# A change to a kernel

A Trainium2 kernel in Tile. Each change is traced through the code before it is run; then its result is given, and at the end why.

## The inputs

From the reference program:

~~~python
kernel_name = 'mk_adj_preln_d4_adj_128_f2ca2a'
~~~

The reference program's inputs, by name, type and shape:

~~~text
x: float32 [64, 256, 128]
adj: float32 [64, 256, 256]
L0_gnn_W: float32 [128, 128]
L0_gnn_b: float32 [128]
L1_gnn_att_w: float32 [256]
L1_gnn_att_b: float32 []
L2_gnn_W1: float32 [256, 128]
L2_gnn_b1: float32 [128]
L2_gnn_g1: float32 [128]
L2_gnn_be1: float32 [128]
L2_gnn_W2: float32 [256, 128]
L2_gnn_b2: float32 [128]
L2_gnn_g2: float32 [128]
L2_gnn_be2: float32 [128]
L3_gnn_ws0: float32 [128, 128]
L3_gnn_bs0: float32 [128]
L3_gnn_wd0: float32 [128, 128]
L3_gnn_bd0: float32 [128]
L3_gnn_wn0: float32 [128, 128]
L3_gnn_bn0: float32 [128]
L3_gnn_wu0: float32 [384, 128]
L3_gnn_bu0: float32 [128]
L3_gnn_ws1: float32 [128, 128]
L3_gnn_bs1: float32 [128]
L3_gnn_wd1: float32 [128, 128]
L3_gnn_bd1: float32 [128]
L3_gnn_wn1: float32 [128, 128]
L3_gnn_bn1: float32 [128]
L3_gnn_wu1: float32 [384, 128]
L3_gnn_bu1: float32 [128]
L3_gnn_ws2: float32 [256, 128]
L3_gnn_bs2: float32 [128]
L3_gnn_wd2: float32 [256, 128]
L3_gnn_bd2: float32 [128]
L3_gnn_wn2: float32 [256, 128]
L3_gnn_bn2: float32 [128]
L3_gnn_wu2: float32 [384, 128]
L3_gnn_bu2: float32 [128]
L3_gnn_ws3: float32 [384, 128]
L3_gnn_bs3: float32 [128]
L3_gnn_wd3: float32 [384, 128]
L3_gnn_bd3: float32 [128]
L3_gnn_wn3: float32 [384, 128]
L3_gnn_bn3: float32 [128]
L3_gnn_wu3: float32 [384, 128]
L3_gnn_bu3: float32 [128]
~~~

## The kernel

This version passes the check below. Parts that the changes do not touch are left out, as marked.

~~~python
from contextlib import ExitStack
import concourse.bass as bass
import concourse.tile as tile
from concourse import mybir
from concourse._compat import with_exitstack
from concourse.masks import make_identity
F32 = mybir.dt.float32
AF = mybir.ActivationFunctionType
ALU = mybir.AluOpType
AX = mybir.AxisListType
BF16 = mybir.dt.bfloat16
FP16 = mybir.dt.float16
P = 128
N = 256
NC = N // P
D = 128
GI = 8
GS = 4
IB, NIB = 32, 8
JB, NJB = 86, 3
NQ = P // IB
NT = NIB * NJB
NF = NC * NJB
CAP = 128
TB = 4
TE = 6
MSGS = 4
LN_EPS = 1e-5
DEG_EPS = 1e-6
MIN_NORM = 1e-15
U_MAX = 1.0 - 2.0**-23
L2_EPS = 1e-12
SIG_MIN = -87.0
def in_turn(main, side):
    got, live = [None, None], [main, side]
    while any(live):
        for n in (0, 0, 1):
            if live[n] is not None:
                try:
                    next(live[n])
                except StopIteration as e:
                    got[n], live[n] = e.value, None
    return got
class Graph:
    pass
class Clock:
    WINDOW, FED = 3.4133, 0.36
    AFTER = {"vector": 0.034, "scalar": 0.034, "gpsimd": 0.07, "tensor": 0.055, "sync": 0.06}
    SETS = {AF.Exp: "natural_log_exp_and_others", AF.Ln: "natural_log_exp_and_others"}
    SETS |= {AF.Gelu: "gelu_and_others", AF.Tanh: "gelu_and_others"}
    def __init__(self, tc):
        self.tc, self.nc = tc, tc.nc
        self.free, self.written, self.read = {}, {}, {}
        self.now = self.end = 0.0
        self.set = self.first = self.kind = None
        self.window, self.fed, self.full = self.WINDOW, 0.0, True
    def __getattr__(self, name):
        return Engine(self, name, getattr(self.nc, name))
    def since(self, time):
        self.end = self.now = max(self.end, time)
    def cost(self, engine, name, begin, out, args, kw):
        def columns(x):
            n = 1
            for k in x.shape[1:]:
                n *= k
            return n
# ... lines 67 to 70 left out
            each = {"reciprocal": 0.0055, "tensor_tensor_scan": 0.002}.get(name, 0.00105)
# ... lines 72 to 111 left out
    LANDING = 2.5
# ... lines 113 to 117 left out
        after = self.AFTER[engine]
# ... lines 119 to 134 left out
    def __init__(self, clock, name, engine):
        self.clock, self.name, self.engine = clock, name, engine
    def __getattr__(self, op):
        f = getattr(self.engine, op)
        def issue(*args, **kw):
            c = self.clock
            c.first = c.first or self.name
            c.end = max(c.end, c.took(self.name, op, args, kw))
            return c.tc.keep_in_program_order(f(*args, **kw))
        return issue
class Sparse:
    def __init__(self, ctx, tc, w, most):
        self.tc, self.nc, self.w, self.most = tc, tc.nc, w, most
        self.const = ctx.enter_context(tc.tile_pool(name="const", bufs=1))
        self.setup()
        self.nc = self.clock = Clock(tc)
        self.sb = ctx.enter_context(tc.tile_pool(name="sb", bufs=2))
        psum = bass.MemoryType.PSUM
        self.free = {"ps": 5, "psm": 2, "psa": 1}
        for name, bufs in self.free.items():
            setattr(self, name, ctx.enter_context(tc.tile_pool(name=name, bufs=bufs, space=psum)))
        self.free |= {"msg": MSGS}
        self.closed = dict.fromkeys(self.free, 0.0)
    def t(self, name, shape, bufs=None, dtype=F32):
        return self.sb.tile(shape, dtype, tag=name, name=name, bufs=bufs)
    def bank(self, pool, shape=(P, NC, N)):
        yield from self.take(pool.name)
        return pool.tile(list(shape), F32, tag="bank", name="bank")
    def take(self, name):
        while self.free[name] == 0:
            self.clock.since(self.closed[name])
            yield
        self.free[name] -= 1
    def close(self, pool):
        self.give(pool.name)
    def give(self, name):
        self.free[name] += 1
        self.closed[name] = self.clock.end
    def c(self, name, shape, dtype=F32):
        return self.const.tile(shape, dtype, tag=name, name=name)
    def column(self, name, src, out=None):
        if out is None:
            out = self.c(name, [P, 1])
        self.nc.sync.dma_start(out=out, in_=src.rearrange("(p o) -> p o", o=1))
        return out
    def row(self, name, src, out=None):
        if out is None:
            out = self.c(name, [P, src.shape[0]])
        self.nc.sync.dma_start(out=out, in_=src.rearrange("(o f) -> o f", o=1).broadcast_to([P, src.shape[0]]))
        return out
    def matrix(self, name, src, pool=None):
        k = src.shape[0] // P
        out = (pool or self.const).tile([P, k, src.shape[1]], F32, tag=name, name=name)
        self.nc.sync.dma_start(out=out, in_=src.rearrange("(k p) n -> p k n", p=P))
        return out
    def full(self, name, shape, value):
        out = self.c(name, shape)
        self.nc.vector.memset(out, value)
        return out
    def mm(self, out, pairs):
        for n, (lhsT, rhs) in enumerate(pairs):
            self.nc.tensor.matmul(out, lhsT=lhsT, rhs=rhs, start=n == 0, stop=n == len(pairs) - 1)
    def pow(self, out, base, exponent):
        self.nc.gpsimd.tensor_tensor(out, base, exponent, ALU.pow)
    def rsqrt(self, out, base, least, op=ALU.add):
        self.nc.gpsimd.tensor_scalar(out, base, least, None, op)
        self.pow(out, out, self.mhalf[:, : out.shape[1]])
    def dot(self, out, a, b):
        junk = self.t("junk", [P, D], bufs=1)
        self.nc.vector.tensor_tensor_reduce(
            out=junk, in0=a, in1=b, scale=1.0, scalar=0.0, op0=ALU.mult, op1=ALU.add, accum_out=out
        )
    @staticmethod
    def over(row, n):
        return row.rearrange("p (o d) -> p o d", o=1).to_broadcast([P, n, row.shape[1]])
    @staticmethod
    def along(col, n):
        return col.rearrange("p (k o) -> p k o", o=1).to_broadcast([P, col.shape[1], n])
    @staticmethod
    def width(j):
        return min(JB, N - j * JB)
    def ready(self, n, part):
        return self.left[part] >= n and all(self.left[other] > n - k for other, k in self.behind[part])
    def at(self, n, part):
        times = [self.when.get((other, n - k), 0.0) for other, k in [(part, 1)] + self.behind[part]]
        return max(times)
    def leave(self, n, part):
        self.left[part] = n + 1
        self.when[part, n] = self.clock.end
    def together(self, n, pieces):
        ends = []
        def piece(one):
            yield from one
            ends.append(self.clock.end)
        self.live += [[self.clock.end, n, "", piece(one), None] for one in pieces]
        while len(ends) < len(pieces):
            yield
        self.clock.since(max(ends))
    def enter(self, n, old, new):
        while not self.ready(n, new):
            yield
        self.leave(n, old)
        self.clock.since(self.at(n, new))
        yield
# ... lines 239 to 244 left out
        self.mhalf = self.full("mhalf", [P, NT], -0.5)
# ... lines 246 to 271 left out
    def setup_layer3(self):
        nc, w = self.nc, self.w
        self.wsd, self.bsd, self.wn, self.bu = [], [], [], []
        with ExitStack() as pools:
            sb = pools.enter_context(self.tc.tile_pool(name="fold", bufs=2))
            ps = pools.enter_context(self.tc.tile_pool(name="foldp", bufs=2, space=bass.MemoryType.PSUM))
            for n in range(4):
# ... lines 279 to 284 left out
                for m, (s, part) in enumerate((("s", 0), ("d", 2), ("n", 1))):
                    raw = self.matrix("raw", w[f"L3_gnn_w{s}{n}"], sb)
                    for kk in range(k):
                        pt = ps.tile([P, P], F32, tag="pt", name="pt")
                        nc.tensor.transpose(pt, raw[:, kk, :], self.ident)
                        rawT = sb.tile([P, P], F32, tag="rawT", name="rawT")
                        nc.vector.tensor_copy(rawT, pt)
                        pw = ps.tile([P, P], F32, tag="pw", name="pw")
                        self.mm(pw, [(rawT, wu[:, part, :])])
                        nc.vector.tensor_copy(wn[:, kk, :] if m == 2 else wsd[:, kk, m * D : (m + 1) * D], pw)
                    b = sb.tile([P, 1], F32, tag="b", name="b")
                    self.column(None, w[f"L3_gnn_b{s}{n}"], b)
                    pb = ps.tile([P, P], F32, tag="pb", name="pb")
# ... lines 298 to 312 left out
    def setup_lanes(self):
# ... lines 314 to 328 left out
        incl = lane1
        nc.gpsimd.affine_select(
            out=incl, in_=self.ones, pattern=[[1, P]], compare_op=ALU.is_ge, fill=0.0, base=0, channel_multiplier=-1
        )
        for q in range(1, NQ):
            cols = slice(q * IB, (q + 1) * IB)
            nc.gpsimd.affine_select(
                out=incl[:, cols],
                in_=incl[:, cols],
                pattern=[[0, IB]],
                compare_op=ALU.is_ge,
                fill=0.0,
                base=-q * IB,
                channel_multiplier=1,
            )
        self.incl = self.c("inclb", [P, P], BF16)
        nc.vector.tensor_copy(self.incl, incl)
        self.excl = self.c("exclb", [P, P], BF16)
        nc.vector.tensor_tensor(self.excl, incl, self.ident, ALU.subtract)
        iota = dict(allow_small_or_imprecise_dtypes=True)
        self.lane = self.c("lane", [P, CAP], FP16)
        nc.gpsimd.iota(self.lane, [[1, CAP]], base=0, channel_multiplier=0, **iota)
        self.lanep = self.c("lanep", [P, 1])
        nc.gpsimd.iota(self.lanep, [[0, 1]], base=1, channel_multiplier=1, **iota)
        nc.gpsimd.iota(lane1, [[1, CAP]], base=1, channel_multiplier=0, **iota)
        nc.vector.memset(lane1[P - IB :], 1.0)
        self.lane1 = self.over(lane1, NJB)
        self.pos = []
        for n in range(3):
            pos = self.c(f"pos{n}", [P, NF, P], BF16)
            nc.vector.memset(pos, 0.0)
            for f in range(NF):
                for q in range(NQ):
                    rows = slice(q * IB, (q + 1) * IB)
                    nc.vector.tensor_copy(pos[rows, f, P - IB :], identb[rows, rows])
            self.pos.append(pos)
        self.entries = self.c("entries", [P, NJB, NIB, 2 * IB + 4])
        nc.gpsimd.memset(self.entries, 0.0)
        self.table = self.c("table", [P, NIB, NJB, D])
        nc.gpsimd.memset(self.table, 0.0)
    def norm_scale(self, x, name):
        nc = self.nc
        st = self.t("lnst" + name, [P, NC, 6])
        mv = self.t("lnmv" + name, [P, NC, 2])
        for c in range(NC):
            nc.vector.bn_stats(st[:, c, :], x[:, c, :])
            yield
        for c in range(NC):
            nc.vector.bn_aggr(mv[:, c, :], st[:, c, :])
            yield
        rs = self.t("lnrs" + name, [P, NC])
        yield
        self.rsqrt(rs, mv[:, :, 1], LN_EPS)
        yield
        return mv[:, :, 0], rs
    def pre_norm(self, x, name, ones=False, bufs=(1, 1)):
        nc = self.nc
        h = self.t("h" + name, [P, NC, D + ones], bufs=bufs[0])
        if ones:
            nc.gpsimd.memset(h[:, :, D:], 1.0)
            yield
        mean, rs = yield from self.norm_scale(x, name)
# ... lines 391 to 411 left out
        nc.vector.tensor_reduce(g.nrm, adj, AX.X, ALU.add, apply_absolute_value=True)
# ... lines 413 to 473 left out
        at = self.t("at", [P, 2, NF])
# ... lines 475 to 484 left out
        pos = g.pos = self.pos[n % 3]
# ... lines 486 to 494 left out
        own = g.own = self.t("own", [P, NF, CAP], bufs=3, dtype=BF16)
# ... lines 496 to 507 left out
        def block_row(i):
            c, q = divmod(i, NQ)
            rows = slice(q * IB, (q + 1) * IB)
            pr = yield from self.bank(self.ps, (P, NJB, CAP))
            for j in range(NJB):
                f = c * NJB + j
                self.mm(pr[:, j, :], [(pos[rows, f, :], own[rows, f, :])])
            yield
            nc.vector.tensor_tensor(g.hot[:, i * NJB : (i + 1) * NJB, :], pr, self.lane1, ALU.is_equal)
            yield
            self.close(self.ps)
            yield
        def targets(q):
            rows = slice(q * IB, (q + 1) * IB)
            pr = yield from self.bank(self.ps, (P, NC, NJB, IB))
            for c in range(NC):
                for j in range(NJB):
                    f = c * NJB + j
                    self.mm(pr[:, c, j, :], [(own[rows, f, :], pos[rows, f, P - IB :])])
            yield
            nc.scalar.copy(g.tgt.rearrange("p (c q j) t -> p c q j t", c=NC, q=NQ)[:, :, q], pr)
            yield
            self.close(self.ps)
            yield
        yield from self.together(n, [block_row(i) for i in range(NIB)] + [targets(q) for q in range(NQ)])
    def layer0(self, n, g):
# ... lines 534 to 550 left out
        for c in range(NC):
            nc.vector.scalar_tensor_tensor(y[:, c, :], pout[:, c, :], g.nrm[:, c : c + 1], self.b0, ALU.mult, ALU.add)
            yield
        self.close(self.ps)
        neg = self.t("h0", [P, NC, D], bufs=1)
        nc.vector.tensor_scalar_min(neg, y, 0.0)
        yield
        nc.scalar.activation(neg, neg, AF.Exp)
        yield
        g.x1 = self.t("x1", [P, NC, D], bufs=3)
        nc.vector.scalar_tensor_tensor(g.x1, y, 0.0, x, ALU.max, ALU.add)
        yield
        nc.vector.scalar_tensor_tensor(g.x1, neg, -1.0, g.x1, ALU.add, ALU.add)
        yield
    def atanh_over(self, s2, k, name):
        nc = self.nc
        nc.vector.tensor_scalar_max(s2, s2, MIN_NORM)
        yield
        rsn = self.t(name + "rsn", [P, k])
        self.pow(rsn, s2, self.mhalf[:, :k])
        yield
        v = self.t(name + "v", [P, k])
        r = self.t(name + "r", [P, k])
        wl = self.t(name + "wl", [P, k])
        nc.vector.tensor_tensor(v, s2, rsn, ALU.mult)
        yield
        nc.vector.tensor_scalar_min(v, v, U_MAX)
        yield
        nc.vector.tensor_scalar(r, v, -1.0, 1.0, ALU.mult, ALU.add)
        yield
        nc.vector.reciprocal(r, r)
        yield
        nc.vector.tensor_tensor(v, v, r, ALU.mult)
        yield
        nc.vector.tensor_scalar(wl, v, 2.0, 1.0, ALU.mult, ALU.add)
        yield
        nc.vector.tensor_scalar_add(r, wl, -1.0)
        yield
        nc.scalar.activation(wl, wl, AF.Ln)
        yield
        nc.vector.reciprocal(r, r)
        yield
        nc.vector.tensor_tensor(v, v, rsn, ALU.mult)
        yield
        nc.vector.tensor_tensor(v, v, r, ALU.mult)
        yield
        nc.vector.tensor_tensor(v, v, wl, ALU.mult)
        yield
        return v
    def layer1(self, n, g):
        nc = self.nc
        x, entries = g.x1, self.entries
        h, hT = yield from self.pre_norm(x, "1", ones=True, bufs=(3, 2))
        node = self.t("node", [P, NC, 2, 4], bufs=3)
        nc.gpsimd.memset(node, 0.0)
        yield
        x2 = self.t("x2", [P, NC], bufs=4)
        for c in range(NC):
            self.dot(x2[:, c : c + 1], h[:, c, :D], h[:, c, :D])
            yield
        bm = self.t("bm", [P, NC], bufs=4)
        nc.vector.tensor_scalar(bm, x2, -1.0, 1.0, ALU.mult, ALU.add)
        yield
        nc.vector.tensor_copy(node[:, :, :, 0], self.along(x2, 2))
        yield
        nc.vector.tensor_copy(node[:, :, 0, 1], bm)
        yield
        nc.vector.tensor_copy(node[:, :, 1, 2], bm)
        yield
        s2 = self.t("ns2", [P, NC])
        nc.vector.tensor_copy(s2, x2)
        yield
        ath = yield from self.atanh_over(s2, NC, "n")
        plr = yield from self.bank(self.ps, (P, NC, 2))
        for c in range(NC):
            self.mm(plr[:, c, :], [(hT[:, c * P : (c + 1) * P], self.attw)])
        yield
        nc.vector.tensor_tensor(node[:, :, :, 3], plr, self.along(ath, 2), ALU.mult)
        yield
        self.close(self.ps)
        nc.vector.tensor_scalar(node[:, :, 0, 3], node[:, :, 0, 3], self.attb[:, 0:1], None, ALU.add)
        yield
        yield from self.enter(n, "layer1", "pairs")
        for js in ((0, 1), (2,)):
# ... lines 635 to 640 left out
            for k, j in enumerate(js):
                w = self.width(j)
                nc.scalar.copy(entries[:w, j, :, :IB], pt[:w, k, :].rearrange("p (i t) -> p i t", t=IB))
                yield
            self.close(self.ps)
            yield
        pr = yield from self.bank(self.ps, (P, NIB, 8))
        for j in range(NJB):
            pairs = []
            for c in range(NC):
                at = P + j * JB - c * P
                if at + JB > P and at < 2 * P:
                    pairs.append((self.shift[:, at : at + JB], node[:, c, 0, :]))
            self.mm(pr[:JB, j, :4], pairs)
        for i in range(NIB):
            c, q = divmod(i, NQ)
            self.mm(pr[P - IB :, i, 4:], [(self.ident[:, q * IB : (q + 1) * IB], node[:, c, 1, :])])
        yield
        near = pr[:JB, :NJB, :4].rearrange("p j (o k) -> p j o k", o=1).to_broadcast([JB, NJB, NIB, 4])
        nc.vector.tensor_copy(entries[:JB, :, :, 2 * IB :], near)
        yield
        far = pr[P - IB :, :, 4:].rearrange("p (o i) k -> p o i k", o=1).to_broadcast([IB, NJB, NIB, 4])
        nc.vector.tensor_copy(entries[P - IB :, :, :, 2 * IB :], far)
        yield
        self.close(self.ps)
        yield
        for js in ((0, 1), (2,)):
# ... lines 668 to 672 left out
            for k, j in enumerate(js):
                w = self.width(j)
                nc.scalar.copy(entries[:w, j, :, IB : 2 * IB], pg[:w, k, :].rearrange("p (i t) -> p i t", t=IB))
                yield
            self.close(self.ps)
            yield
        at = self.t("lat", [P, NT, 4], bufs=1)
        g.wgt = self.t("wgt", [P, NT, IB], bufs=3)
        prod = self.t("prod", [P, NT])
        def entries_of(t0):
            k = min(TE, NT - t0)
            pq = yield from self.bank(self.ps, (P, TE, 2 * IB + 4))
            for t in range(t0, t0 + k):
                i, j = divmod(t, NJB)
                self.mm(pq[:, t - t0, :], [(g.hot[:, t, :], entries[:, j, i, :])])
            yield
            nc.scalar.copy(at[:, t0 : t0 + k, :], pq[:, :k, 2 * IB :])
            yield
            tgt = g.tgt[:, t0 : t0 + k, :]
            nc.vector.tensor_tensor(g.wgt[:, t0 : t0 + k, :], pq[:, :k, :IB], tgt, ALU.mult)
            yield
            nc.vector.tensor_tensor(pq[:, :k, IB : 2 * IB], pq[:, :k, IB : 2 * IB], tgt, ALU.mult)
            yield
            nc.vector.tensor_reduce(prod[:, t0 : t0 + k], pq[:, :k, IB : 2 * IB], AX.X, ALU.add)
            yield
            self.close(self.ps)
            yield
        yield from self.together(n, [entries_of(t0) for t0 in range(0, NT, TE)])
        bb = self.t("bb", [P, NT])
        nc.vector.tensor_tensor(bb, at[:, :, 1], at[:, :, 2], ALU.mult)
        yield
        dist = self.t("dist", [P, NT], bufs=3)
        nc.vector.scalar_tensor_tensor(dist, prod, -2.0, at[:, :, 0], ALU.mult, ALU.add)
        yield
        den = self.t("den", [P, NT], bufs=3)
        nc.vector.scalar_tensor_tensor(den, dist, 0.0, bb, ALU.max, ALU.add)
        yield
        nc.vector.tensor_scalar_max(dist, dist, 0.0)
        yield
        nc.vector.tensor_scalar_max(den, den, MIN_NORM)
        yield
        nc.vector.reciprocal(den, den)
        yield
        s2 = self.t("es2", [P, NT], bufs=3)
        nc.vector.tensor_tensor(s2, dist, den, ALU.mult)
        yield
        sg = self.t("sg", [P, NT], bufs=3)
        nc.vector.tensor_scalar_max(sg, at[:, :, 3], SIG_MIN)
        yield
        nc.scalar.activation(sg, sg, AF.Exp, scale=-1.0)
        yield
        yield from self.enter(n, "pairs", "ball")
        src = self.t("src", [P, NT, JB + 1], bufs=1)
        def sources(i):
            c, q = divmod(i, NQ)
            rows = slice(q * IB, (q + 1) * IB)
            ps = yield from self.bank(self.ps, (P, NJB, JB))
            for j in range(NJB):
                f = c * NJB + j
                self.mm(ps[:, j, :], [(g.own[rows, f, :], g.pos[rows, f, :JB])])
            yield
            nc.vector.tensor_scalar(src[:, i * NJB : (i + 1) * NJB, :JB], ps, self.lanep, None, ALU.is_equal)
            yield
            self.close(self.ps)
            yield
        ow = self.t("ow", [P, NT, IB], bufs=1)
        def weights():
            ath = yield from self.atanh_over(s2, NT, "e")
            nc.vector.tensor_scalar_add(sg, sg, 1.0)
            yield
            nc.vector.reciprocal(sg, sg)
            yield
            nc.vector.tensor_tensor(ath, ath, den, ALU.mult)
            yield
            nc.vector.tensor_tensor(ath, ath, sg, ALU.mult)
            yield
            nc.vector.scalar_tensor_tensor(ath, dist, 0.0, ath, ALU.is_gt, ALU.mult)
            yield
            nc.vector.tensor_copy(src[:, :, JB], dist)
            yield
            nc.gpsimd.tensor_tensor(ow, g.wgt, self.along(ath, IB), ALU.mult)
            yield
        yield from self.together(n, [weights()] + [sources(i) for i in range(NIB)])
        wt = self.t("wt", [P, NC, NJB * JB], bufs=1)
        rd = self.t("rd", [P, NC], bufs=3)
        for c in range(NC):
            pw = yield from self.bank(self.ps, (P, NJB, JB + 1))
            for j in range(NJB):
                for q in range(NQ):
                    t = (c * NQ + q) * NJB + j
                    self.mm(pw[q * IB : (q + 1) * IB, j, :], [(ow[:, t, :], src[:, t, :])])
            yield
            nc.scalar.copy(wt[:, c].rearrange("p (b j) -> p b j", j=JB), pw[:, :, :JB])
            yield
            nc.vector.tensor_reduce(rd[:, c : c + 1], pw[:, :, JB], AX.X, ALU.add)
            yield
            self.close(self.ps)
            yield
        yield from self.enter(n, "ball", "map")
# ... lines 772 to 778 left out
        yield
        self.close(self.ps)
        yield
        psup = yield from self.bank(self.ps, (P, NC, D + 1))
        for c in range(NC):
            self.mm(psup[:, c, :], [(wT[:, k, c * P : (c + 1) * P], h[:, k, :]) for k in range(NC)])
        yield
        m = self.t("m", [P, NC])
        nc.vector.tensor_scalar_max(m, bm, MIN_NORM)
        yield
        rsum = self.t("rsum", [P, NC])
        nc.vector.tensor_tensor(rsum, psup[:, :, D], bm, ALU.mult)
        yield
        nc.vector.tensor_tensor(rsum, rd, rsum, ALU.add)
        yield
        u = self.t("u", [P, NC, D], bufs=1)
        un2 = self.t("un2", [P, NC])
        for c in range(NC):
            nc.vector.tensor_scalar_mul(u[:, c, :], h[:, c, :D], rsum[:, c : c + 1])
            yield
            nc.vector.scalar_tensor_tensor(u[:, c, :], psup[:, c, :D], bm[:, c : c + 1], u[:, c, :], ALU.mult, ALU.subtract)
            yield
            nc.vector.tensor_scalar_mul(u[:, c, :], u[:, c, :], m[:, c : c + 1])
            yield
            self.dot(un2[:, c : c + 1], u[:, c, :], u[:, c, :])
            yield
        self.close(self.ps)
        nc.vector.tensor_scalar_max(un2, un2, MIN_NORM)
        yield
        un = self.t("un", [P, NC])
        self.pow(un, un2, self.half[:, :NC])
        yield
        run = self.t("run", [P, NC])
        nc.vector.reciprocal(run, un)
        yield
        nc.vector.reciprocal(m, m)
        yield
        nc.vector.tensor_tensor(un, un, m, ALU.mult)
        yield
        nc.scalar.activation(un, un, AF.Tanh)
        yield
        nc.vector.tensor_tensor(un, un, run, ALU.mult)
        yield
        y2 = self.t("y2", [P, NC])
        xy = self.t("xy", [P, NC])
        for c in range(NC):
            nc.vector.tensor_scalar_mul(u[:, c, :], u[:, c, :], un[:, c : c + 1])
            yield
            self.dot(y2[:, c : c + 1], u[:, c, :], u[:, c, :])
            yield
            self.dot(xy[:, c : c + 1], h[:, c, :D], u[:, c, :])
            yield
        nc.vector.tensor_scalar(xy, xy, 2.0, 1.0, ALU.mult, ALU.add)
        yield
        dn = self.t("dn", [P, NC])
        nc.vector.tensor_tensor(dn, x2, y2, ALU.mult)
        yield
        nc.vector.tensor_tensor(dn, dn, xy, ALU.add)
        yield
        nc.vector.tensor_scalar_max(dn, dn, MIN_NORM)
        yield
        nc.vector.reciprocal(dn, dn)
        yield
        nc.vector.tensor_tensor(xy, xy, y2, ALU.add)
        yield
        nc.vector.tensor_tensor(xy, xy, dn, ALU.mult)
        yield
        nc.vector.tensor_tensor(bm, bm, dn, ALU.mult)
        yield
        g.x2 = self.t("x2o", [P, NC, D], bufs=3)
        for c in range(NC):
            yield
            nc.vector.scalar_tensor_tensor(g.x2[:, c, :], h[:, c, :D], xy[:, c : c + 1], x[:, c, :], ALU.mult, ALU.add)
            yield
            nc.vector.scalar_tensor_tensor(g.x2[:, c, :], u[:, c, :], bm[:, c : c + 1], g.x2[:, c, :], ALU.mult, ALU.add)
            yield
        yield
    def messages(self, pre, m, k):
        nc = self.nc
        sq = self.t("sq", [P, TB], bufs=4)
        for a in range(k):
            junk = self.t("junk3", [P, D])
            nc.scalar.activation(junk, pre[:, a, :], AF.Square, accum_out=sq[:, a : a + 1])
            yield
        yield
# ... lines 864 to 875 left out
    def layer2(self, n, g):
# ... lines 877 to 879 left out
        own = self.t("mown", [P, NC, D])
        table = self.table
        def diagonal():
            po = yield from self.bank(self.ps, (P, NC, D))
            for c in range(NC):
                self.mm(po[:, c, :], [(hT[:, c * P : (c + 1) * P], self.w1[:, k, :]) for k in range(2)])
            yield
            nc.vector.tensor_tensor(own, po, self.over(self.b1, NC), ALU.add)
            yield
            self.close(self.ps)
            yield
            yield from self.messages(own, own, NC)
        def sources():
            pa = yield from self.bank(self.ps, (P, NJB, D))
            for j in range(NJB):
                w = self.width(j)
                self.mm(pa[:w, j, :], [(hT[:, j * JB : j * JB + w], self.w1[:, 0, :])])
            yield
            a = self.t("a", [P, NJB, D], bufs=1)
            w = self.width(NJB - 1)
            b1 = self.over(self.b1, NJB)
            nc.vector.tensor_tensor(a[:JB, : NJB - 1], pa[:JB, : NJB - 1], b1[:JB, : NJB - 1], ALU.add)
            yield
            nc.vector.tensor_tensor(a[:w, NJB - 1], pa[:w, NJB - 1], self.b1[:w], ALU.add)
            yield
            self.close(self.ps)
            while self.left["messages"] < n:
                yield
            self.clock.since(self.when.get(("messages", n - 1), 0.0))
            yield
            for c in range(NC):
                rows = slice(c * NQ, (c + 1) * NQ)
                for js, k in ((slice(0, NJB - 1), JB), (slice(NJB - 1, NJB), w)):
                    near = a[:k, js].rearrange("p (o j) d -> p o (j d)", o=1)
                    nc.gpsimd.tensor_copy(
                        table[:k, rows, js].rearrange("p i j d -> p i (j d)"),
                        near.to_broadcast([k, NQ, near.shape[2]]),
                    )
                    yield
# ... lines 919 to 935 left out
        pagg = self.psa.tile([P, NC, D], F32, tag="pagg", name="pagg")
# ... lines 937 to 957 left out
        yield from self.together(n, [block_sums(c, j) for c in range(NC) for j in range(NJB)])
# ... lines 959 to 1045 left out
    def load(self, n, g, x, adj, out):
        nc = self.nc
        g.x, g.adj, g.out = self.t("x", [P, NC, D]), self.t("adj", [P, NC, N], bufs=5), out[n]
        nc.sync.dma_start(out=g.adj, in_=adj[n].rearrange("(c p) n -> p c n", p=P))
        nc.sync.dma_start(out=g.x, in_=x[n].rearrange("(c p) d -> p c d", p=P))
        yield
    def run(self, x, adj, out, B):
        def point(one):
            at = []
            while hasattr(one, "gi_frame") and one.gi_frame:
                at.append((one.gi_code.co_name, one.gi_frame.f_lineno))
                one = one.gi_yieldfrom
            return tuple(at)
# ... lines 1059 to 1114 left out
class Dense:
    def __init__(self, ctx, tc, w):
        self.tc, self.nc, self.w = tc, tc.nc, w
        self.const = ctx.enter_context(tc.tile_pool(name="const", bufs=1))
        self.sb = ctx.enter_context(tc.tile_pool(name="sb", bufs=2))
        self.pair = ctx.enter_context(tc.tile_pool(name="pair", bufs=1))
        self.big = ctx.enter_context(tc.tile_pool(name="big", bufs=2))
        self.ps = ctx.enter_context(tc.tile_pool(name="ps", bufs=4, space=bass.MemoryType.PSUM))
        self.psr = ctx.enter_context(tc.tile_pool(name="psr", bufs=2, space=bass.MemoryType.PSUM))
        self.setup()
    def t(self, name, shape, pool=None, bufs=None):
        return (pool or self.sb).tile(shape, F32, tag=name, name=name, bufs=bufs)
    def kept(self, name, shape):
        return self.t(name, shape, bufs=1)
    def bank(self):
        return self.ps.tile([P, NC, N], F32, tag="bank", name="bank")
    def c(self, name, shape):
        return self.const.tile(shape, F32, tag=name, name=name)
    def column(self, name, src):
        out = self.c(name, [P, 1])
        self.nc.sync.dma_start(out=out, in_=src.rearrange("(p o) -> p o", o=1))
        return out
    def row(self, name, src, out=None):
        if out is None:
            out = self.c(name, [P, src.shape[0]])
        self.nc.sync.dma_start(out=out, in_=src.rearrange("(o f) -> o f", o=1).broadcast_to([P, src.shape[0]]))
        return out
    def matrix(self, name, src):
        k = src.shape[0] // P
        out = self.c(name, [P, k, src.shape[1]])
        self.nc.sync.dma_start(out=out, in_=src.rearrange("(k p) n -> p k n", p=P))
        return out
    def full(self, name, shape, value):
        out = self.c(name, shape)
        self.nc.vector.memset(out, value)
        return out
# ... lines 1151 to 1156 left out
        self.mhalf = self.full("mhalf", [P, NC], -0.5)
# ... lines 1158 to 1197 left out
    def mm(self, out, pairs):
        for n, (lhsT, rhs) in enumerate(pairs):
            self.nc.tensor.matmul(out, lhsT=lhsT, rhs=rhs, start=n == 0, stop=n == len(pairs) - 1)
    def pow(self, out, base, exponent):
        self.nc.gpsimd.tensor_tensor(out, base, exponent, ALU.pow)
    def rsqrt(self, out, x, tmp):
        nc = self.nc
        nc.scalar.activation(out, x, AF.Sqrt)
        yield
        nc.vector.reciprocal(out, out)
        yield
        nc.gpsimd.tensor_tensor(tmp, x, out, ALU.mult)
        yield
        nc.vector.scalar_tensor_tensor(tmp, tmp, -0.5, out, ALU.mult, ALU.mult)
        nc.vector.scalar_tensor_tensor(out, tmp, 1.5, out, ALU.add, ALU.mult)
# ... lines 1213 to 1221 left out
        junk = self.t("junk1", [P, D])
# ... lines 1223 to 1240 left out
        yield from self.normalize(h, x, relu=True)
# ... lines 1242 to 1249 left out
    def spread(self, out, cols):
        for c, col in enumerate(cols):
            self.mm(out[:, c * P : (c + 1) * P], [(col.to_broadcast([P, P]), self.ident)])
# ... lines 1253 to 1256 left out
        nc.vector.tensor_reduce(deg, adj, AX.X, ALU.add, apply_absolute_value=True)
# ... lines 1258 to 1284 left out
    def layer1(self, x, adjT):
        nc = self.nc
        F = NC * N
        h, hT = yield from self.pre_norm(x, ones=True)
        junk = self.t("junk1", [P, D])
# ... lines 1290 to 1293 left out
        x2 = self.t("x2", [P, NC])
        bm = self.t("bm", [P, NC])
# ... lines 1296 to 1306 left out
        dist = self.t("dist", [P, NC, N], self.pair)
        rden = self.t("rden", [P, NC, N], self.pair)
# ... lines 1309 to 1317 left out
        s2 = self.t("s2", [P, F + NC], self.pair)
# ... lines 1319 to 1323 left out
        rsn = self.t("rsn", [P, F + NC], self.pair)
# ... lines 1325 to 1335 left out
        wl = self.t("wl", [P, F + NC], self.pair)
# ... lines 1337 to 1343 left out
        ath = self.t("ath", [P, F + NC], self.pair)
# ... lines 1345 to 1356 left out
        sg = self.t("sg", [P, NC, N], self.pair)
# ... lines 1358 to 1360 left out
        nc.scalar.activation(sg, sg, AF.Exp, scale=-1.0)
# ... lines 1362 to 1382 left out
        rsum = self.t("rsum", [P, NC])
# ... lines 1384 to 1386 left out
        un2 = self.t("un2", [P, NC])
# ... lines 1388 to 1394 left out
        un = self.t("un", [P, NC])
        self.pow(un, un2, self.half)
        yield
        run = self.t("run", [P, NC])
# ... lines 1399 to 1404 left out
        y2 = self.t("y2", [P, NC])
        xy = self.t("xy", [P, NC])
# ... lines 1407 to 1412 left out
        dn = self.t("dn", [P, NC])
# ... lines 1414 to 1426 left out
        return xo
    def dot(self, out, a, b, junk):
        self.nc.vector.tensor_tensor_reduce(
            out=junk, in0=a, in1=b, scale=1.0, scalar=0.0, op0=ALU.mult, op1=ALU.add, accum_out=out
        )
# ... lines 1432 to 1465 left out
    def layer2_messages(self, adj_rows, front):
# ... lines 1467 to 1469 left out
        junk = self.t("junk2", [P, N])
        def summed(i0, z, ab):
            for g in range(GI):
                self.dot(agg[:, i0 + g : i0 + g + 1], z[:, g, :], ab[:, g, :], junk)
                if g % 2:
                    yield
        before = None
        for i0 in range(0, N, GI):
# ... lines 1478 to 1480 left out
            for g0 in range(0, GI, GS):
                pr = self.psr.tile([P, GS, N], F32, tag="pr", name="pr")
# ... lines 1483 to 1494 left out
    def layer2_tail(self, front, agg):
# ... lines 1496 to 1513 left out
        return xo
    def inverse_norms(self, rows, name):
        nc = self.nc
        s = self.t("l2s", [P, NC])
        junk = self.t("junk2", [P, N])
# ... lines 1519 to 1574 left out
    def load(self, b, x, adj, x_dram, adj_dram):
        self.nc.sync.dma_start(out=x, in_=x_dram[b].rearrange("(c p) d -> p c d", p=P))
        self.nc.sync.dma_start(out=adj, in_=adj_dram[b].rearrange("(c p) n -> p c n", p=P))
# ... lines 1578 to 1593 left out
    def messages(self, b, adj_dram, front):
        def adj_rows(i0):
            return adj_dram[b, i0 : i0 + GI, :].rearrange("(o g) n -> o g n", o=1).broadcast_to([P, GI, N])
        return self.layer2_messages(adj_rows, front[0])
    def tail(self, b, out, front, agg):
        x = yield from self.layer2_tail(front[0], agg)
        x = yield from self.layer3(x, *front[1])
        self.nc.sync.dma_start(out=out[b].rearrange("(c p) d -> p c d", p=P), in_=x)
@with_exitstack
def net_kernel(ctx: ExitStack, tc: tile.TileContext, ins, out: bass.AP):
    x, adj = ins["x"], ins["adj"]
    B = x.shape[0]
    nc = tc.nc
    kept = ctx.enter_context(tc.tile_pool(name="kept", bufs=1))
    most = kept.tile([P, NF], F32, tag="most", name="most")
# ... lines 1609 to 1611 left out
    one = kept.tile([P, 2], F32, tag="one", name="one")
    nc.vector.tensor_reduce(one[:, 0:1], most, AX.X, ALU.max)
    nc.gpsimd.partition_all_reduce(one[:, 1:2], one[:, 0:1], P, bass.bass_isa.ReduceOp.max)
    over = kept.tile([P, 1], mybir.dt.int32, tag="over", name="over")
    nc.vector.tensor_scalar(over, one[:, 1:2], float(CAP), None, ALU.is_gt)
    over = nc.values_load(over[0:1, 0:1], min_val=0, max_val=1)
# ... lines 1618 to 1626 left out
_INS = ["x", "adj", "L0_gnn_W", "L0_gnn_b", "L1_gnn_att_w", "L1_gnn_att_b"]
_INS += [f"L2_gnn_{n}" for n in ("W1", "b1", "g1", "be1", "W2", "b2", "g2", "be2")]
_INS += [f"L3_gnn_{n}{i}" for i in range(4) for n in ("ws", "bs", "wd", "bd", "wn", "bn", "wu", "bu")]
def kernel(**inputs):
# ... lines 1631 to 1635 left out
    for name in _INS:
        a = _np.atleast_1d(_np.ascontiguousarray(inputs[name]))
        arrays[f"in_{name}_dram"] = a
        args[name] = nc.dram_tensor(f"in_{name}_dram", a.shape, mybir.dt.from_np(a.dtype), kind="ExternalInput").ap()
    out = nc.dram_tensor("out_0_dram", inputs["x"].shape, F32, kind="ExternalOutput").ap()
# ... lines 1641 to 1645 left out
~~~

## The check

Each version is built for the chip and then run in the instruction-level simulator with its race detector on. The run must end, and the outputs must be finite and agree with the reference within bounds. A version can fail by a data race, a semaphore race, a deadlock, NaN or inf, wrong values, a read of memory that it has not written, or a refusal by the build. The simulator fills memory that was never written with NaN and refuses most reads of bytes that still belong to an earlier tile. Tile gives a tile its slot at its first write; tiles of one tag take their slots in the order in which the code first writes them, while other ready work may be reordered; a deadlock over slots is found when the kernel is built. The race detector takes semaphore waits and drains, with what follows from them, as order. Queue order serves between TensorE's matmuls and transposes, except in the row-tile case below; on another engine it does not order a compute instruction's write after an earlier compute instruction's read, whatever the distance. It also counts as data races, when nothing orders them, two engines on one PSUM bank and 32-partition quadrant, reads included; two matmuls from different row tiles of one tiling mode into one bank and quadrant; and two Pool instructions in which different Q7 cores both read or both write the same 16 partitions, the cores being counted from each operand's start partition. A wait on an engine's compute instruction covers its earlier compute instructions. Most reads of SBUF or PSUM bytes last written under another tensor's name are refused, padding included.

## Change 1, to the kernel above

~~~diff
--- before.py
+++ after.py
@@ -348,8 +348,6 @@
         iota = dict(allow_small_or_imprecise_dtypes=True)
         self.lane = self.c("lane", [P, CAP], FP16)
         nc.gpsimd.iota(self.lane, [[1, CAP]], base=0, channel_multiplier=0, **iota)
-        self.lanep = self.c("lanep", [P, 1])
-        nc.gpsimd.iota(self.lanep, [[0, 1]], base=1, channel_multiplier=1, **iota)
         nc.gpsimd.iota(lane1, [[1, CAP]], base=1, channel_multiplier=0, **iota)
         nc.vector.memset(lane1[P - IB :], 1.0)
         self.lane1 = self.over(lane1, NJB)
@@ -362,8 +360,14 @@
                     rows = slice(q * IB, (q + 1) * IB)
                     nc.vector.tensor_copy(pos[rows, f, P - IB :], identb[rows, rows])
             self.pos.append(pos)
-        self.entries = self.c("entries", [P, NJB, NIB, 2 * IB + 4])
+        self.entries = self.c("entries", [P, NJB, NIB, 2 * IB + 5])
         nc.gpsimd.memset(self.entries, 0.0)
+        lanep = self.c("lanep", [P, 1])
+        nc.gpsimd.iota(lanep, [[0, 1]], base=1, channel_multiplier=1, **iota)
+        nc.vector.tensor_copy(self.entries[:JB, :, :, 2 * IB + 4], lanep[:JB, 0:1].to_broadcast([JB, NT]).rearrange("p (j i) -> p j i", j=NJB))
+        near = self.c("near", [P, JB])
+        nc.gpsimd.iota(near, [[1, JB]], base=1, channel_multiplier=0, **iota)
+        self.near = self.over(near, NT)
         self.table = self.c("table", [P, NIB, NJB, D])
         nc.gpsimd.memset(self.table, 0.0)
     def norm_scale(self, x, name):
@@ -564,15 +568,16 @@
         yield
     def atanh_over(self, s2, k, name):
         nc = self.nc
-        nc.vector.tensor_scalar_max(s2, s2, MIN_NORM)
-        yield
-        rsn = self.t(name + "rsn", [P, k])
-        self.pow(rsn, s2, self.mhalf[:, :k])
-        yield
+        ln = self.t(name + "ln", [P, k])
         v = self.t(name + "v", [P, k])
         r = self.t(name + "r", [P, k])
-        wl = self.t(name + "wl", [P, k])
-        nc.vector.tensor_tensor(v, s2, rsn, ALU.mult)
+        nc.gpsimd.tensor_scalar(ln, s2, MIN_NORM, None, ALU.max)
+        yield
+        nc.scalar.activation(ln, ln, AF.Ln)
+        yield
+        nc.scalar.activation(v, ln, AF.Exp, scale=0.5)
+        yield
+        nc.scalar.activation(ln, ln, AF.Exp, scale=-0.5)
         yield
         nc.vector.tensor_scalar_min(v, v, U_MAX)
         yield
@@ -580,23 +585,11 @@
         yield
         nc.vector.reciprocal(r, r)
         yield
-        nc.vector.tensor_tensor(v, v, r, ALU.mult)
-        yield
-        nc.vector.tensor_scalar(wl, v, 2.0, 1.0, ALU.mult, ALU.add)
-        yield
-        nc.vector.tensor_scalar_add(r, wl, -1.0)
-        yield
-        nc.scalar.activation(wl, wl, AF.Ln)
-        yield
-        nc.vector.reciprocal(r, r)
-        yield
-        nc.vector.tensor_tensor(v, v, rsn, ALU.mult)
-        yield
-        nc.vector.tensor_tensor(v, v, r, ALU.mult)
-        yield
-        nc.vector.tensor_tensor(v, v, wl, ALU.mult)
-        yield
-        return v
+        nc.vector.scalar_tensor_tensor(v, v, 1.0, r, ALU.add, ALU.mult)
+        yield
+        nc.scalar.activation(v, v, AF.Ln)
+        yield
+        return v, ln
     def layer1(self, n, g):
         nc = self.nc
         x, entries = g.x1, self.entries
@@ -617,10 +610,9 @@
         yield
         nc.vector.tensor_copy(node[:, :, 1, 2], bm)
         yield
-        s2 = self.t("ns2", [P, NC])
-        nc.vector.tensor_copy(s2, x2)
-        yield
-        ath = yield from self.atanh_over(s2, NC, "n")
+        ath, rsn = yield from self.atanh_over(x2, NC, "n")
+        nc.vector.scalar_tensor_tensor(ath, ath, 0.5, rsn, ALU.mult, ALU.mult)
+        yield
         plr = yield from self.bank(self.ps, (P, NC, 2))
         for c in range(NC):
             self.mm(plr[:, c, :], [(hT[:, c * P : (c + 1) * P], self.attw)])
@@ -657,10 +649,10 @@
             self.mm(pr[P - IB :, i, 4:], [(self.ident[:, q * IB : (q + 1) * IB], node[:, c, 1, :])])
         yield
         near = pr[:JB, :NJB, :4].rearrange("p j (o k) -> p j o k", o=1).to_broadcast([JB, NJB, NIB, 4])
-        nc.vector.tensor_copy(entries[:JB, :, :, 2 * IB :], near)
+        nc.vector.tensor_copy(entries[:JB, :, :, 2 * IB : 2 * IB + 4], near)
         yield
         far = pr[P - IB :, :, 4:].rearrange("p (o i) k -> p o i k", o=1).to_broadcast([IB, NJB, NIB, 4])
-        nc.vector.tensor_copy(entries[P - IB :, :, :, 2 * IB :], far)
+        nc.vector.tensor_copy(entries[P - IB :, :, :, 2 * IB : 2 * IB + 4], far)
         yield
         self.close(self.ps)
         yield
@@ -676,12 +668,12 @@
                 yield
             self.close(self.ps)
             yield
-        at = self.t("lat", [P, NT, 4], bufs=1)
+        at = self.t("lat", [P, NT, 5])
         g.wgt = self.t("wgt", [P, NT, IB], bufs=3)
         prod = self.t("prod", [P, NT])
         def entries_of(t0):
             k = min(TE, NT - t0)
-            pq = yield from self.bank(self.ps, (P, TE, 2 * IB + 4))
+            pq = yield from self.bank(self.ps, (P, TE, 2 * IB + 5))
             for t in range(t0, t0 + k):
                 i, j = divmod(t, NJB)
                 self.mm(pq[:, t - t0, :], [(g.hot[:, t, :], entries[:, j, i, :])])
@@ -699,7 +691,7 @@
             yield
         yield from self.together(n, [entries_of(t0) for t0 in range(0, NT, TE)])
         bb = self.t("bb", [P, NT])
-        nc.vector.tensor_tensor(bb, at[:, :, 1], at[:, :, 2], ALU.mult)
+        nc.gpsimd.tensor_tensor(bb, at[:, :, 1], at[:, :, 2], ALU.mult)
         yield
         dist = self.t("dist", [P, NT], bufs=3)
         nc.vector.scalar_tensor_tensor(dist, prod, -2.0, at[:, :, 0], ALU.mult, ALU.add)
@@ -707,52 +699,49 @@
         den = self.t("den", [P, NT], bufs=3)
         nc.vector.scalar_tensor_tensor(den, dist, 0.0, bb, ALU.max, ALU.add)
         yield
-        nc.vector.tensor_scalar_max(dist, dist, 0.0)
+        nc.gpsimd.tensor_scalar(dist, dist, 0.0, None, ALU.max)
         yield
         nc.vector.tensor_scalar_max(den, den, MIN_NORM)
         yield
-        nc.vector.reciprocal(den, den)
+        rden = self.t("rden", [P, NT])
+        nc.vector.reciprocal(rden, den)
         yield
         s2 = self.t("es2", [P, NT], bufs=3)
-        nc.vector.tensor_tensor(s2, dist, den, ALU.mult)
+        nc.vector.tensor_tensor(s2, dist, rden, ALU.mult)
         yield
         sg = self.t("sg", [P, NT], bufs=3)
-        nc.vector.tensor_scalar_max(sg, at[:, :, 3], SIG_MIN)
+        nc.gpsimd.tensor_scalar(sg, at[:, :, 3], SIG_MIN, None, ALU.max)
         yield
         nc.scalar.activation(sg, sg, AF.Exp, scale=-1.0)
         yield
         yield from self.enter(n, "pairs", "ball")
         src = self.t("src", [P, NT, JB + 1], bufs=1)
-        def sources(i):
-            c, q = divmod(i, NQ)
-            rows = slice(q * IB, (q + 1) * IB)
-            ps = yield from self.bank(self.ps, (P, NJB, JB))
-            for j in range(NJB):
-                f = c * NJB + j
-                self.mm(ps[:, j, :], [(g.own[rows, f, :], g.pos[rows, f, :JB])])
-            yield
-            nc.vector.tensor_scalar(src[:, i * NJB : (i + 1) * NJB, :JB], ps, self.lanep, None, ALU.is_equal)
-            yield
-            self.close(self.ps)
-            yield
         ow = self.t("ow", [P, NT, IB], bufs=1)
+        yield
+        def sources():
+            for i in range(NIB):
+                ts = slice(i * NJB, (i + 1) * NJB)
+                nc.vector.tensor_tensor(
+                    src[:, ts, :JB], self.along(at[:, ts, 4], JB), self.near[:, ts], ALU.is_equal
+                )
+                yield
         def weights():
-            ath = yield from self.atanh_over(s2, NT, "e")
-            nc.vector.tensor_scalar_add(sg, sg, 1.0)
+            ath, rsn = yield from self.atanh_over(s2, NT, "e")
+            nc.vector.scalar_tensor_tensor(sg, sg, 1.0, den, ALU.add, ALU.mult)
             yield
             nc.vector.reciprocal(sg, sg)
             yield
-            nc.vector.tensor_tensor(ath, ath, den, ALU.mult)
+            nc.vector.scalar_tensor_tensor(sg, dist, 0.0, sg, ALU.is_gt, ALU.mult)
+            yield
+            nc.gpsimd.tensor_copy(src[:, :, JB], dist)
+            yield
+            nc.vector.scalar_tensor_tensor(ath, ath, 0.5, rsn, ALU.mult, ALU.mult)
             yield
             nc.vector.tensor_tensor(ath, ath, sg, ALU.mult)
             yield
-            nc.vector.scalar_tensor_tensor(ath, dist, 0.0, ath, ALU.is_gt, ALU.mult)
-            yield
-            nc.vector.tensor_copy(src[:, :, JB], dist)
-            yield
             nc.gpsimd.tensor_tensor(ow, g.wgt, self.along(ath, IB), ALU.mult)
             yield
-        yield from self.together(n, [weights()] + [sources(i) for i in range(NIB)])
+        yield from self.together(n, [weights(), sources()])
         wt = self.t("wt", [P, NC, NJB * JB], bufs=1)
         rd = self.t("rd", [P, NC], bufs=3)
         for c in range(NC):
@@ -784,66 +773,75 @@
             self.mm(psup[:, c, :], [(wT[:, k, c * P : (c + 1) * P], h[:, k, :]) for k in range(NC)])
         yield
         m = self.t("m", [P, NC])
-        nc.vector.tensor_scalar_max(m, bm, MIN_NORM)
+        nc.gpsimd.tensor_scalar(m, bm, MIN_NORM, None, ALU.max)
         yield
         rsum = self.t("rsum", [P, NC])
         nc.vector.tensor_tensor(rsum, psup[:, :, D], bm, ALU.mult)
         yield
-        nc.vector.tensor_tensor(rsum, rd, rsum, ALU.add)
+        nc.gpsimd.tensor_tensor(rsum, rd, rsum, ALU.add)
         yield
         u = self.t("u", [P, NC, D], bufs=1)
         un2 = self.t("un2", [P, NC])
-        for c in range(NC):
-            nc.vector.tensor_scalar_mul(u[:, c, :], h[:, c, :D], rsum[:, c : c + 1])
+        y2 = self.t("y2", [P, NC])
+        xy = self.t("xy", [P, NC])
+        for c in range(NC):
+            nc.scalar.activation(u[:, c, :], h[:, c, :D], AF.Identity, scale=rsum[:, c : c + 1])
             yield
             nc.vector.scalar_tensor_tensor(u[:, c, :], psup[:, c, :D], bm[:, c : c + 1], u[:, c, :], ALU.mult, ALU.subtract)
             yield
-            nc.vector.tensor_scalar_mul(u[:, c, :], u[:, c, :], m[:, c : c + 1])
-            yield
-            self.dot(un2[:, c : c + 1], u[:, c, :], u[:, c, :])
+            junk = self.t("junku", [P, D])
+            nc.scalar.activation(junk, u[:, c, :], AF.Square, accum_out=y2[:, c : c + 1])
+            yield
+            self.dot(xy[:, c : c + 1], h[:, c, :D], u[:, c, :])
             yield
         self.close(self.ps)
-        nc.vector.tensor_scalar_max(un2, un2, MIN_NORM)
+        nc.gpsimd.tensor_tensor(un2, y2, m, ALU.mult)
+        yield
+        nc.gpsimd.tensor_tensor(un2, un2, m, ALU.mult)
+        yield
+        nc.gpsimd.tensor_scalar(un2, un2, MIN_NORM, None, ALU.max)
         yield
         un = self.t("un", [P, NC])
         self.pow(un, un2, self.half[:, :NC])
         yield
-        run = self.t("run", [P, NC])
-        nc.vector.reciprocal(run, un)
-        yield
-        nc.vector.reciprocal(m, m)
-        yield
-        nc.vector.tensor_tensor(un, un, m, ALU.mult)
-        yield
-        nc.scalar.activation(un, un, AF.Tanh)
-        yield
-        nc.vector.tensor_tensor(un, un, run, ALU.mult)
-        yield
-        y2 = self.t("y2", [P, NC])
-        xy = self.t("xy", [P, NC])
-        for c in range(NC):
-            nc.vector.tensor_scalar_mul(u[:, c, :], u[:, c, :], un[:, c : c + 1])
-            yield
-            self.dot(y2[:, c : c + 1], u[:, c, :], u[:, c, :])
-            yield
-            self.dot(xy[:, c : c + 1], h[:, c, :D], u[:, c, :])
-            yield
-        nc.vector.tensor_scalar(xy, xy, 2.0, 1.0, ALU.mult, ALU.add)
+        f = self.t("fu", [P, NC])
+        rm = self.t("rm", [P, NC])
+        nc.vector.reciprocal(rm, m)
+        yield
+        nc.vector.tensor_tensor(rm, un, rm, ALU.mult)
+        yield
+        nc.scalar.activation(rm, rm, AF.Tanh)
+        yield
+        nc.vector.reciprocal(f, un)
+        yield
+        nc.gpsimd.tensor_tensor(f, f, m, ALU.mult)
+        yield
+        nc.gpsimd.tensor_tensor(f, f, rm, ALU.mult)
+        yield
+        nc.gpsimd.tensor_tensor(y2, y2, f, ALU.mult)
+        yield
+        nc.gpsimd.tensor_tensor(y2, y2, f, ALU.mult)
+        yield
+        nc.gpsimd.tensor_tensor(xy, xy, f, ALU.mult)
+        yield
+        nc.gpsimd.tensor_scalar(xy, xy, 2.0, 1.0, ALU.mult, ALU.add)
         yield
         dn = self.t("dn", [P, NC])
-        nc.vector.tensor_tensor(dn, x2, y2, ALU.mult)
-        yield
-        nc.vector.tensor_tensor(dn, dn, xy, ALU.add)
-        yield
-        nc.vector.tensor_scalar_max(dn, dn, MIN_NORM)
+        nc.gpsimd.tensor_tensor(dn, x2, y2, ALU.mult)
+        yield
+        nc.gpsimd.tensor_tensor(dn, dn, xy, ALU.add)
+        yield
+        nc.gpsimd.tensor_scalar(dn, dn, MIN_NORM, None, ALU.max)
         yield
         nc.vector.reciprocal(dn, dn)
         yield
-        nc.vector.tensor_tensor(xy, xy, y2, ALU.add)
-        yield
-        nc.vector.tensor_tensor(xy, xy, dn, ALU.mult)
-        yield
-        nc.vector.tensor_tensor(bm, bm, dn, ALU.mult)
+        nc.gpsimd.tensor_tensor(xy, xy, y2, ALU.add)
+        yield
+        nc.gpsimd.tensor_tensor(xy, xy, dn, ALU.mult)
+        yield
+        nc.gpsimd.tensor_tensor(bm, bm, dn, ALU.mult)
+        yield
+        nc.gpsimd.tensor_tensor(bm, bm, f, ALU.mult)
         yield
         g.x2 = self.t("x2o", [P, NC, D], bufs=3)
         for c in range(NC):
~~~

### Trace

1. Hunks in order.
- setup_lanes: `self.lanep` goes; `entries` widens from 68 to 69 columns; column 68 gets partition+1 on rows `:JB`; new const `near` [128, 86].
- `atanh_over`: rebuilt on Ln and Exp; `s2` is no longer clamped in place; returns `v, ln`.
- Node call: takes `x2` directly; scales by `0.5 * rsn`.
- The `near` and `far` copies are limited to columns 64:68.
- `lat` becomes 5 wide with the pool's 2 slots instead of 1; `pq` becomes 69 wide.
- `bb`, `dist`, `sg` clamps move to GpSimd; new tag `rden`; `den` keeps its raw value.
- `sources` loses its matmuls and banks and reads `at[:, ts, 4]` in stage "ball".
- Stage "map": small ops move to GpSimd and ScalarE; the scale of `u` is folded into `f`; tags `junku`, `fu`, `rm`.

2. Setup. `entries[:JB, :, :, 68]` is [86, 3, 8]; the source broadcast is [86, 24] split with j=3, so the shapes agree. The memset precedes the copy on the same tile, which Tile tracks. Rows 86 to 127 of column 68 stay 0. The narrowed copies leave column 68 alone. `self.lanep` has no printed reader left; adjacency is partly left out. `over(near, 24)[:, ts]` is [128, 3, 86], as is `along(at[:, ts, 4], 86)`.

3. Does `pq` fit its bank? 6 × 69 × 4 = 1656 bytes of 2048. Trips t0 = 0, 6, 12, 18 each have k = 6; the last output ends at column 414. `pq[:, :k, 64:]` is 5 wide, equal to `at`. Each matmul is a single group with `start` true.

4. Does column 4 of `at` give the old `src`? `at[e, t, 4]` is the sum over p of `hot[p, t, e] * entries[p, j, i, 68]`. For p < 86, `hot[p, t, e]` tests the sum over r of `pos[r, f, p] * own[r, f, e]` against `lane1`, which is e+1. The old `src[e, t, s]` tested the sum over r of `own[r, f, e] * pos[r, f, s]` against `lanep`, also e+1. So old `src[e, t, s]` equals `hot[s, t, e]`. With one hit per lane, `at` holds s+1 (at most 86) and equals `near[s]` = s+1; an empty lane gives 0 and matches nothing. That a lane has one hit depends on the filling of `pos`, which is left out. Exactness needs the fp32 product with a 0/1 weight to return small integers unchanged, as expected of values to 86.

5. Is `at` overwritten by the next graph? It is now read in "ball" of graph n while "pairs" of n+1 writes its own `lat`. Two slots cover that. Graph n+2 needs the slot of n. `ready` demands `self.left[part] >= n`, so n+2 enters "pairs" once n+1 has left it. Graph n+1 leaves "pairs" only inside `enter(n, "pairs", "ball")`, after `ready(n+1, "ball")`, which needs `left["ball"] >= n+1`: graph n has left "ball". All `sources` reads of graph n are then already issued, ahead of n+2's first write. That chain closes the slot question. `rden` is written and read within "pairs". `den` has 3 slots.

6. `atanh_over` values. `ln` = log(max(s2, 1e-15)), at least -34.5; `v` = exp(ln/2) = sqrt; the in-place `ln` = exp(-ln/2) comes after `v` is formed, at most 3.2e7. With v ≤ 1 − 2^-23, r ≤ 8.4e6 and (1+v)·r ≤ 1.7e7, so Ln is finite. The old result was v·r·rsn·log(wl)/(wl−1) with wl−1 ≈ 2vr, that is 0.5·rsn·log((1+v)/(1−v)). Both callers apply `0.5` and `rsn`. The old form corrected rounding at small v and had 1/0 exposure; the new one gives log(1+2v) with absolute error near 1e-7, significant only for v below about 1e-4. Inputs are layer-normed rows, x2 at most about 128 and far above 1, so node v clamps to `U_MAX`. For edges with dist = 0, `is_gt` zeroes a finite factor. Near the clamp 1−v is sensitive to the rounding of the square root; the old sqrt via pow had the same sensitivity, with a different rounding. For edges, s2 = dist/(dist+bb) with bb = (1−x2_i)(1−x2_j) in the thousands and dist at most about 256, so v is far from both ends. pre_norm is partly left out.

7. Can `(sg+1)*den` overflow? `sg` = exp(−max(a, −87)) ≤ 6e37, and `den` is at most about 16000, so the product can pass 3.4e38 once −a exceeds about 79. The old code took the two reciprocals apart. The logit a is the sum of two `plr * ath` terms; ath is at least about 0.5·log(1.7e7)/11.3 ≈ 0.74, and `plr` is h·attw. A logit of −79 needs |attw| of order 10 or more over a 128-vector with unit entries; the drawn weights are not printed. Even then the reciprocal of inf is 0, the right limit, though inf would appear on the way. Empty lanes: `den` is 1e-15 at the least, `sg+1` finite, reciprocal ≤ 1e15, multiplied by 0 from `is_gt` where dist is 0. A possible fault, dependent on unlikely inputs.

8. Map algebra. Let u0 be `u` before the old `* m`. Old: un = sqrt(max(m²|u0|², min)), final u = u0·m·tanh(un/m)/un. New: `y2` = |u0|², `un2` = y2·m·m, `f` = m·tanh(un/m)/un, `y2` times f², `xy` times f, and `bm` times `dn` times f against the unscaled `u`. These agree. With bm negative, m = 1e-15: un2 clamps to about 1e-15, un = 3e-8, un/m = 3e7, tanh = 1, f = 3e-8; all finite. `m` is no longer inverted in place, so `f*m` uses the raw value. |u0|² stays far below fp32 range.

9. Engine legality. The `psup` readers stay on VectorE; ScalarE reads `h`, `rsum`, `u` in SBUF. Every GpSimd operand in the changed lines (`at`, `dist`, `rd`, `rsum`, `y2`, `xy`, `bm`, `src` among them) is SBUF and starts at partition 0 over 128 partitions, so each core keeps its own 16. `ALU.max` in GpSimd `tensor_scalar` is new in the printed lines; the Trainium skill does not say it is refused. `Square` with `accum_out` mirrors `messages`; each `y2` column is written once before `un2` reads it. `Clock.cost` is partly left out; it sees `AF.Identity` with a pointer scale.

10. Ordering. `dist` is read by VectorE for `den`, then clamped on GpSimd; Tile adds that wait. `src` is written by VectorE (`:JB`) and GpSimd (column 86), disjoint, all 87 columns covered before the `pw` matmuls. Removing the banks of `sources` removes matched take/close pairs. SBUF growth is about 3.5 KiB per partition (`junku` 1024 B, `lat` 576 B, `near` 344 B); the total cannot be formed.

11. Forecast. No certain fault was found. Possible ones, in order of meeting: a build refusal on space or an operand, an inf in step 7, a tolerance miss. The riskiest new access is `at[:, ts, 4]` in "ball", closed by `at = self.t("lat", [P, NT, 5])` taking two slots together with the `enter` chain. A pass is expected.

Verdict before the run: it passes the check (chance of passing: 66 in 100).

### Result

The version produced NaN or inf.

~~~text
NonfiniteError: sg_1160 has 36 nonfinite elements, 1.171875%
~~~

## Trying a fix

Step 7 found it. The 36 elements are 1.171875% of 128 × 24 = 3072, the size of `sg`; `nc.vector.scalar_tensor_tensor(sg, sg, 1.0, den, ALU.add, ALU.mult)` likely overflows there. The repair must keep the two reciprocals apart.

~~~diff
--- before.py
+++ after.py
@@ -704,9 +704,8 @@
         nc.vector.tensor_scalar_max(den, den, MIN_NORM)
         yield
-        rden = self.t("rden", [P, NT])
-        nc.vector.reciprocal(rden, den)
+        nc.vector.reciprocal(den, den)
         yield
         s2 = self.t("es2", [P, NT], bufs=3)
-        nc.vector.tensor_tensor(s2, dist, rden, ALU.mult)
+        nc.vector.tensor_tensor(s2, dist, den, ALU.mult)
         yield
         sg = self.t("sg", [P, NT], bufs=3)
@@ -728,7 +727,9 @@
         def weights():
             ath, rsn = yield from self.atanh_over(s2, NT, "e")
-            nc.vector.scalar_tensor_tensor(sg, sg, 1.0, den, ALU.add, ALU.mult)
+            nc.vector.tensor_scalar_add(sg, sg, 1.0)
             yield
             nc.vector.reciprocal(sg, sg)
+            yield
+            nc.vector.tensor_tensor(sg, sg, den, ALU.mult)
             yield
             nc.vector.scalar_tensor_tensor(sg, dist, 0.0, sg, ALU.is_gt, ALU.mult)
~~~

`sg + 1` stays near 6e37 at most, its reciprocal at most 1, and the inverted `den` at most 1e15, so their product is finite and at worst underflows toward the right limit, 0. `den` keeps its three slots, and dropping `rden` frees space. The extra multiply shifts the issue order slightly. What remains is what the stop hid: the new Ln and Exp rounding against the bounds, and the reordered map stage, whose algebra agrees. Chance of passing: 80 in 100.

The patched version passed the check.

The pass confirms that no inf is formed once `sg + 1` and `den` are inverted apart; the patched version was not run on a chip. The patch cures the fault and gives up the fused add and multiply and the raw `den`. "The repair must keep the two reciprocals apart" is too strong: a cap on `sg` before the product would also avoid inf, at the cost of changed values.

## Why change 1 failed

The deciding rule is fp32 range: a clamp that keeps one factor finite does not keep its product finite. `SIG_MIN = -87.0` holds `Exp` with `scale=-1.0` to e^87 ≈ 6.1e37, only 5.6 times below the maximum. Before the change `den` and `sg + 1` were inverted separately, and only the reciprocals were multiplied into `ath`. A chip would likely overflow too (not run).

The trace in hindsight. Step 7 found the line and the threshold of 79, then closed with "A possible fault, dependent on unlikely inputs." It assumed a size for `attw` and the logits that nothing printed supports, and step 11 forecast a pass on that. Its logit also leaves out `self.attb`, which the printed code adds to one of the two terms. The printed `SIG_MIN = -87.0` sits just under the overflow of `Exp`, a sign that logits that low are provided for and that `sg` has no headroom for a factor in the thousands. The check fails on inf met on the way.

Step 6 is wrong that the old form "had 1/0 exposure": v ≥ 3.2e-8, so 1 + 6.3e-8 rounds up to 1 + 1.2e-7. Step 10's "about 3.5 KiB" is high for the items it lists, which total 1944 B.

The other faults of step 11, build refusal and tolerance miss, did not occur in the patched version, which keeps the GpSimd operations and the new `atanh_over`.

To carry over. When a change forms a new product, such as one reciprocal of a product in place of two reciprocals, multiply the largest values that the factors can take together and compare with 3.4e38. A clamp from below, such as that of `den` at `MIN_NORM`, sets no largest value. A clamp set just below the overflow of `Exp` is to be taken as reachable unless printed inputs rule it out.
